# A change to a kernel

A Trainium2 kernel in raw Bass. Each change is traced through the code before it is run; then its result is given, and at the end why.

## The inputs

From the reference program:

~~~python
kernel_name = 'mk_adaln_d2_jaxref_r8_8f4403'
~~~

The reference program's inputs, by name, type and shape:

~~~text
L0_attn_x: float32 [2, 1024, 128]
L0_attn_w_qkv: float32 [384, 128]
L0_attn_w_proj: float32 [128, 128]
L0_attn_b_proj: float32 [128]
L0_attn_lambda_q1: float32 [4]
L0_attn_lambda_k1: float32 [4]
L0_attn_lambda_q2: float32 [4]
L0_attn_lambda_k2: float32 [4]
L0_attn_sub_norm_w: float32 [8]
L0_ffn_Wqkv: float32 [6, 128, 3072]
L0_ffn_q_scale: float32 [6, 64]
L0_ffn_k_scale: float32 [6, 64]
L0_ffn_Wo: float32 [6, 1024, 128]
L0_ffn_ln_g: float32 [6, 128]
L0_ffn_ln_b: float32 [6, 128]
L0_ffn_W1: float32 [6, 128, 682]
L0_ffn_b1: float32 [6, 682]
L0_ffn_W2: float32 [6, 341, 128]
L0_ffn_b2: float32 [6, 128]
L0_c: float32 [2, 128]
L0_wmod: float32 [128, 768]
L1_attn_Wq: float32 [128, 1024]
L1_attn_Wk: float32 [128, 1024]
L1_attn_Wv: float32 [128, 1024]
L1_attn_Wo: float32 [1024, 128]
L1_attn_bo: float32 [128]
L1_ffn_router_indices: int32 [256, 2]
L1_ffn_routing_weights: float32 [256, 8]
L1_ffn_gate_up_proj: float32 [8, 128, 256]
L1_ffn_gate_up_proj_bias: float32 [8, 256]
L1_ffn_down_proj: float32 [8, 128, 128]
L1_ffn_down_proj_bias: float32 [8, 128]
L1_c: float32 [2, 128]
L1_wmod: float32 [128, 768]
~~~

## The kernel

This version passes the check below. Parts that the changes do not touch are left out, as marked.

~~~python
from contextlib import ExitStack
import numpy as np
import concourse.bass as bass
from concourse import mybir
ALU = mybir.AluOpType
ACT = mybir.ActivationFunctionType
AX = mybir.AxisListType
F32 = mybir.dt.float32
BF16 = mybir.dt.bfloat16
I32 = mybir.dt.int32
ds = bass.ds
P = 128
D = 128
BATCHES, N = 2, 1024
TILES_PER_BATCH = N // P
# ... lines 16 to 18 left out
HEADS_B, DH, W = 16, 64, 32
# ... lines 20 to 25 left out
GROUPS = BATCHES * N // GROUP
HEADS_A, HD_A = 16, 4
VD_A = 2 * HD_A
MAPS = BATCHES * HEADS_A * 2
# ... lines 30 to 35 left out
TERMS = 6
TERMS_Q = ("hi", "hi", "mid", "mid", "hi", "lo")
TERMS_K = ("hi", "mid", "hi", "mid", "lo", "hi")
RING = 4
PAIRS_A = MAPS // 2
# ... lines 41 to 44 left out
ROUTED = 256
# ... lines 46 to 49 left out
    half = np.arange(0, DH, 2, dtype=np.float32)
# ... lines 51 to 66 left out
    before = np.where(k >= a, 0.0, -1e30)
# ... lines 68 to 74 left out
def layer_norm(nc, tag, res, src, dst, scale, shift, groups, width, eps, update=None, staggered=False):
    mean_mat, ident = res["mean_mat"], res["ident"]
    chunks = width // P
    with nc.cleanup_on_exit(), ExitStack() as ctx:
        def sb(name, shape, dt=F32):
            return ctx.enter_context(nc.sbuf_tensor(tag + name, shape, dt))
        def sem(name):
            return nc.alloc_semaphore(tag + name)
# ... lines 83 to 102 left out
        def _(pe):
# ... lines 104 to 108 left out
            for n in range(len(groups)):
# ... lines 110 to 118 left out
                for c in range(chunks):
                    last_mm = pe.matmul(ps_spread[n % 2][:, P * c:P * c + P], inv_sd[n % 2][:, c:c + 1].to_broadcast([P, P]), ident[:], start=True, stop=True)
                last_mm.then_inc(spread_ready, 1)
        @block.scalar
        def _(act):
# ... lines 124 to 131 left out
        def _(dve):
# ... lines 133 to 139 left out
            def centre(n):
# ... lines 141 to 144 left out
                dve.tensor_tensor(centred[n % 2][:], src[:, at:at + width], ps_mean[n % 2][:, 0:width], ALU.subtract).then_inc(centred_ready, 1)
# ... lines 146 to 165 left out
def load_and_modulate(nc, res, x_in, consts_in, c_in, wmod_in):
    x, ident, mod = res["x"], res["ident"], res["mod"]
    with nc.cleanup_on_exit(), ExitStack() as ctx:
        def sb(name, shape, dt=F32):
            return ctx.enter_context(nc.sbuf_tensor("p_" + name, shape, dt))
        def sem(name):
            return nc.alloc_semaphore("p_" + name)
# ... lines 173 to 195 left out
        def _(sp):
            sp.dma_start(ident[:], consts_in["ident"]).then_inc(ident_in, 16)
# ... lines 198 to 205 left out
        def _(pool):
# ... lines 207 to 215 left out
        def _(act):
# ... lines 217 to 223 left out
        def _(pe):
            pe.wait_ge(ident_in, 16)
            pe.wait_ge(x_loaded, 16)
            for n in range(GROUPS):
                if n >= 2:
                    pe.wait_ge(held, n - 1)
                for c in range(4):
                    last_mm = pe.transpose(ps_x[n % 2][:, P * c:P * c + P], tokens[:, 4 * n + c, :], ident[:])
# ... lines 232 to 238 left out
        def _(dve):
# ... lines 240 to 246 left out
            dve.tensor_copy(res["ident_b"][:], ident[:]).then_inc(steps, 1)
# ... lines 248 to 261 left out
def project_maps(nc, res, h, ins):
    ident = res["ident"]
    terms_q, terms_k, v_aug = res["terms_q"], res["terms_k"], res["v_aug"]
    with nc.cleanup_on_exit(), ExitStack() as ctx:
        def sb(name, shape, dt=F32):
            return ctx.enter_context(nc.sbuf_tensor("q_" + name, shape, dt))
        def sem(name):
            return nc.alloc_semaphore("q_" + name)
# ... lines 270 to 298 left out
        def _(sp):
# ... lines 300 to 306 left out
            for i, (to, names) in enumerate(((terms_q, TERMS_Q), (terms_k, TERMS_K))):
                rows = to.rearrange("(b m) (d t) n -> t b (m d) n", b=BATCHES, t=TERMS)
# ... lines 309 to 311 left out
                for t, name in enumerate(names):
                    for b in range(BATCHES):
                        sp.dma_start(rows[t, b], split[name][i][:, b * N:b * N + N]).then_inc(terms_out, 16)
            sp.wait_ge(terms_out, 16 * 2 * TERMS * BATCHES)
        @block.gpsimd
        def _(pool):
            pool.memset(v_aug[:], 1.0).then_inc(ones_set, 1)
        @block.tensor
        def _(pe):
            pe.wait_ge(loaded, 32)
            for i in range(4):
                last_mm = pe.transpose(ps_w[:, i, :], w_rows[:, i, :], ident[:])
# ... lines 324 to 340 left out
        def _(act):
            for G in range(2 * GROUPS):
# ... lines 343 to 345 left out
                act.activation(split["hi"][i][:, cols], ps_qk[G % 2][:], ACT.Copy).then_inc(hi_ready, 1)
                act.wait_ge(rest_ready, G + 1)
                act.activation(split["mid"][i][:, cols], rest[G % 2][:], ACT.Copy).then_inc(mid_ready, 1)
            act.wait_ge(ones_set, 1)
            for n in range(GROUPS):
                act.wait_ge(v_ready, n + 1)
                act.activation(v_aug[:, 4 * n:4 * n + 4, :, 0:VD_A], ps_v[n % 2][:].rearrange("p c (h e) -> p c h e", e=VD_A), ACT.Copy).then_inc(v_held, 1)
# ... lines 353 to 355 left out
        def _(dve):
            dve.wait_ge(w_turned, 1)
            dve.tensor_copy(w_t[:], ps_w[:, 0:3, :]).then_inc(w_held, 1)
            for G in range(2 * GROUPS):
# ... lines 360 to 364 left out
                dve.tensor_tensor(rest[G % 2][:], ps_qk[G % 2][:], split["hi"][i][:, cols], ALU.subtract).then_inc(rest_ready, 1)
                dve.wait_ge(mid_ready, G + 1)
                dve.tensor_tensor(split["lo"][i][:, cols], rest[G % 2][:], split["mid"][i][:, cols], ALU.subtract).then_inc(lo_ready, 1)
# ... lines 368 to 370 left out
            dve.tensor_reduce(lam_sums[:], lam_products[:], AX.X, ALU.add).then_inc(lam_steps, 1)
            dve.wait_ge(exps_ready, 1)
            dve.tensor_tensor(res["minus_lam"][:], lam_exps[:, 1:2], lam_exps[:, 0:1], ALU.subtract).then_inc(lam_steps, 1)
# ... lines 374 to 378 left out
def join_maps(nc, res):
    x, joined, head_mean, ident = res["x"], res["joined"], res["head_mean"], res["ident"]
    with nc.cleanup_on_exit(), ExitStack() as ctx:
        def sb(name, shape, dt=F32):
            return ctx.enter_context(nc.sbuf_tensor("j_" + name, shape, dt))
        def sem(name):
            return nc.alloc_semaphore("j_" + name)
# ... lines 386 to 423 left out
        def _(pool):
            pool.memset(eps[:], EPS_A * SHRINK * SHRINK).then_inc(eps_set, 1)
        @block.vector
        def _(dve):
# ... lines 428 to 457 left out
                dve.tensor_tensor(x[:, at:at + GROUP], x[:, at:at + GROUP], gated[n % 2][:], ALU.add).then_inc(x_ready, 1)
            invert(0)
            for n in range(GROUPS):
                join(n)
                if n + 1 < GROUPS:
                    invert(n + 1)
                keep(n)
                dve.wait_ge(kept_spread, n + 1)
                if n >= 2:
                    dve.wait_ge(y_ready, n - 1)
                dve.tensor_tensor(normed[n % 2][:], diff[n % 2][:], ps_kept[:], ALU.mult).then_inc(normed_ready, 1)
                if n >= 1:
                    update(n - 1)
            update(GROUPS - 1)
        @block.scalar
        def _(act):
            def widen(n):
                act.wait_ge(inv_ready, n + 1)
                if n >= 2:
                    act.wait_ge(inv_spread, n - 1)
                act.activation(inv_wide[n % 2][:].rearrange("p s c h e -> p (s c h) e"),
                               inv[n % 2][:].rearrange("p s c h -> p (s c h)").unsqueeze(2).to_broadcast([P, 2 * CH * HEADS_A, VD_A]), ACT.Copy).then_inc(inv_widened, 1)
            act.wait_ge(eps_set, 1)
            widen(0)
            for n in range(GROUPS):
                b = n // 2
                act.wait_ge(clipped_ready, n + 1)
                if n >= 2:
                    act.wait_ge(ms_ready, n - 1)
                act.activation(square[n % 2][:], clipped[n % 2][:], ACT.Square, scale=SHRINK).then_inc(square_ready, 1)
                if n + 1 < GROUPS:
                    widen(n + 1)
                act.wait_ge(ms_ready, n + 1)
                if n >= 2:
                    act.wait_ge(inv_rms_ready, n - 1)
                act.activation(rms[n % 2][:], ps_ms[:], ACT.Sqrt, bias=eps[:, 0:1]).then_inc(rms_ready, 1)
                act.wait_ge(y_ready, n + 1)
                if n >= 2:
                    act.wait_ge(x_ready, n - 1)
                act.activation(gated[n % 2][:], ps_y[:], ACT.Identity, scale=res["mod"][:, 0, 2, b:b + 1], bias=res["gated_bias"][:, b:b + 1]).then_inc(gated_ready, 1)
        @block.tensor
        def _(pe):
            head_column = head_mean[:, ::VD_A]
            def denominators_of(n):
                b, lo = n // 2, (n % 2) * GROUP
                if n >= 1:
                    pe.wait_ge(inv_ready, n)
                for side in range(2):
                    for c in range(CH):
                        last_mm = pe.matmul(ps_den[:, side, c, :], joined[b][:, 1, side, lo + P * c:lo + P * c + P], head_column, start=True, stop=True)
                last_mm.then_inc(den_turned, 1)
                pe.wait_ge(inv_widened, n + 1)
                if n >= 1:
                    pe.wait_ge(mean_ready, n)
                for side in range(2):
                    for c in range(CH):
                        last_mm = pe.matmul(ps_inv[:, side, P * c:P * c + P], inv_wide[n % 2][:, side, c].rearrange("p h e -> p (h e)"),
                                            ident[:], start=True, stop=True)
                last_mm.then_inc(inv_spread, 1)
            denominators_of(0)
            for n in range(GROUPS):
                if n + 1 < GROUPS:
                    denominators_of(n + 1)
                pe.wait_ge(square_ready, n + 1)
                if n >= 1:
                    pe.wait_ge(kept_ready, n)
                for c in range(CH):
                    last_mm = pe.matmul(ps_ms[:, c, :], square[n % 2][:, P * c:P * c + P], head_column, start=True, stop=True)
                last_mm.then_inc(ms_ready, 1)
                pe.wait_ge(kept_ready, n + 1)
                if n >= 1:
                    pe.wait_ge(normed_ready, n)
                for c in range(CH):
                    last_mm = pe.matmul(ps_kept[:, P * c:P * c + P], kept[n % 2][:, c].rearrange("p h e -> p (h e)"),
                                        ident[:], start=True, stop=True)
                last_mm.then_inc(kept_spread, 1)
                pe.wait_ge(normed_ready, n + 1)
                if n >= 1:
                    pe.wait_ge(gated_ready, n)
# ... lines 537 to 542 stand in the diff
        def pb(name, shape, dt=F32):
            return ctx.enter_context(nc.psum_tensor("a_" + name, shape, dt))
        def sem(name):
            return nc.alloc_semaphore("a_" + name)
# ... lines 547 to 582 stand in the diff
            def operands(p):
                slot = p % RING
                for side in range(2):
                    for copy in range(2):
                        lo = group(side, copy)
                        sp.dma_start(q_op[slot][lo:lo + ROWS, :], terms_q[2 * p + side]).then_inc(operands_in[slot], 16)
# ... lines 589 to 601 stand in the diff
                sp.wait_ge(out_held, p + 1)
                for side in range(2):
                    for half in range(2):
                        for kind in range(2):
                            lo = group(side, half) + VD_A * kind
                            sp.dma_start(joined[b][at:at + VD_A, kind, side, 512 * half:512 * half + 512],
                                         outT[p % 2][lo:lo + VD_A, :]).then_inc(out_sent[p % 2], 16)
            for p in range(RING - 1):
                sp.wait_ge(ones_set, p + 1)
                operands(p)
            rows(0)
            for p in range(PAIRS_A):
# ... lines 614 to 626 stand in the diff
        @block.gpsimd
# ... lines 628 to 653 stand in the diff
            def max_scores_of(u):
                p, qt, side = u // UNITS, u % UNITS // 2, u % 2
                slot = p % RING
                if u % UNITS == 0:
# ... lines 658 to 742 stand in the diff
    y, z, ident, ident_b, mean_mat = res["y"], res["z"], res["ident"], res["ident_b"], res["mean_mat"]
    rope_base, band, inner_tile = res["rope_base"], res["band"], res["inner_tile"]
    PAIRS = HEADS_B // 2
    with nc.cleanup_on_exit(), ExitStack() as ctx:
        def sb(name, shape, dt=F32):
            return ctx.enter_context(nc.sbuf_tensor("b_" + name, shape, dt))
        def pb(name, shape, dt=F32):
            return ctx.enter_context(nc.psum_tensor("b_" + name, shape, dt))
        def sem(name):
            return nc.alloc_semaphore("b_" + name)
        w_qkv = sb("w_qkv", [P, 2 * 3 * INNER])
        w_o = sb("w_o", [P, PAIRS, D])
        w_1 = sb("w_1", [P, 2 * MLP])
        w_2 = sb("w_2", [P, 3, D])
        bias_1 = sb("bias_1", [P, 6])
        vecs = sb("vecs", [P, 3])
        head_scale = sb("head_scale", [P, 4, DH])
        rope = sb("rope", [P, 2 * 4 * TILES_PER_BATCH, DH])
        xs = [sb(f"xs{i}", [P, P]) for i in range(2)]
        square_q = sb("square_q", [P, INNER])
        square_k = sb("square_k", [P, INNER])
        rot_q = sb("rot_q", [P, HEADS_B, DH])
        rot_k = sb("rot_k", [P, HEADS_B, DH])
        turned_q = sb("turned_q", [P, HEADS_B, DH])
        turned_k = sb("turned_k", [P, HEADS_B, DH])
        norm2 = sb("norm2", [P, 2 * HEADS_B])
        unused = sb("unused", [P, 1])
        norm = sb("norm", [P, 2 * HEADS_B])
        floored = sb("floored", [P, 2 * HEADS_B])
        inv_norm = sb("inv_norm", [P, 2 * HEADS_B])
        qT = sb("qT", [P, PAIRS, P])
        kT = [sb(f"kT{i}", [P, PAIRS, 2, W + P]) for i in range(2)]
        v = [sb(f"v{i}", [P, INNER]) for i in range(2)]
        v_edge = [sb(f"v_edge{i}", [P, INNER]) for i in range(2)]
        probs = sb("probs", [P, HEADS_B, 2, W])
        row_max = sb("row_max", [P, HEADS_B])
        row_sum = sb("row_sum", [P, HEADS_B])
        inv_sum = sb("inv_sum", [P, HEADS_B])
        packed = sb("packed", [P, HEADS_B, W])
        probsT = sb("probsT", [P, HEADS_B, P])
        edgeT = sb("edgeT", [P, HEADS_B, W])
        ones = sb("ones", [P, HEADS_B])
        outT = sb("outT", [P, PAIRS, P])
        centred = sb("centred", [P, GROUP])
        square_z = sb("square_z", [P, GROUP])
        sd = sb("sd", [P, GROUP // P])
        inv_sd = sb("inv_sd", [P, GROUP // P])
        scaled = sb("scaled", [P, GROUP])
        xn = sb("xn", [P, 2, GROUP])
        gelu = sb("gelu", [P, 3, GROUP])
        gated = sb("gated", [P, 3, GROUP])
        psQ = pb("psQ", [P, INNER])
        psK = pb("psK", [P, INNER])
        psS = pb("psS", [P, INNER])
        psD = [pb(f"psD{i}", [P, 512]) for i in range(2)]
        ps_gate = [psQ[:, 0:512], psQ[:, 512:1024], psK[:, 0:512]]
        ps_up = [psK[:, 512:1024], psS[:, 0:512], psS[:, 512:1024]]
        ps_norm = [psS[:, 512:1024], psD[1][:]]
        ps_y = [psD[0][:], psK[:, 0:512]]
        zeroed = sem("zeroed")
        w_qkv_in = sem("w_qkv_in")
        w_o_in = sem("w_o_in")
        scales_in = sem("scales_in")
        w_mlp_in = sem("w_mlp_in")
        rope_ready = sem("rope_ready")
        xs_ready = sem("xs_ready")
        q_ready = sem("q_ready")
        k_ready = sem("k_ready")
        v_half = sem("v_half")
        v_held = sem("v_held")
        v_edge_in = sem("v_edge_in")
        square_q_ready = sem("square_q_ready")
        square_k_ready = sem("square_k_ready")
        norm2_ready = sem("norm2_ready")
        norm_ready = sem("norm_ready")
        floored_ready = sem("floored_ready")
        inv_norm_ready = sem("inv_norm_ready")
        parts_q_ready = sem("parts_q_ready")
# ... lines 821 to 833 left out
        exp_ready = sem("exp_ready")
# ... lines 835 to 860 left out
        T8 = TILES_PER_BATCH
        LAST = DEPTH - 1
        TABLES = 4 * T8
        def tile_at(b, s, lag):
            return (b * T8 + s - lag) % TILES if isinstance(s, int) else b * T8 + s - lag
        def column(t):
            return t * P + t // T8 + 1
        def first_half(l, b):
            return isinstance(l, int) and l == 0 and b == 0
        def stream(eng, step, middle=None, mlp=None):
            def half(l, b, first=False):
                step(l, b, 0, 0, (0,) if first else (0, 1, 2))
                at = l * TILES + b * T8
                if first:
# ... lines 875 to 879 left out
                if mlp and not first:
                    mlp(l - 1 + b, 1 - b, at + 2, at)
                with eng.Fori(1, T8 // 2) as turn:
# ... lines 883 to 897 left out
        def _(sp):
            def load_qkv(l, slot):
                at = slot * 3 * INNER
# ... lines 901 to 921 left out
            def step(l, b, s, par, lags, ahead=None):
                if 0 in lags:
                    T = l * TILES + b * T8 + s
# ... lines 925 to 946 left out
        def _(pool):
# ... lines 948 to 956 left out
            for b in range(BATCHES):
                pool.memset(y[64:P, column(b * T8):column(b * T8) + 1], 0.0).then_inc(zeroed, 1)
# ... lines 959 to 961 left out
            def tables(l):
                pool.wait_ge(scales_in, 16 * 6 * (l + 1))
                for i in range(4):
                    pool.tensor_tensor(rope[:, ds(l % 2 * TABLES + i * T8, T8), :], rope_base[:, i],
                                       head_scale[:, i:i + 1, :].to_broadcast([P, T8, DH]), ALU.mult).then_inc(rope_ready, 1)
# ... lines 967 to 969 left out
            def step(l, b, s, par, lags, ahead=None):
                T = l * TILES + b * T8 + s
# ... lines 972 to 980 left out
                if 2 in lags:
# ... lines 982 to 990 left out
                    for j in (2, 3):
                        rows = slice(W * j, W * j + W)
                        pool.tensor_tensor(probsT[W * j - W:W * j, :, rows], packed[rows], ones[rows].unsqueeze(2).to_broadcast([W, HEADS_B, W]),
                                           ALU.mult).then_inc(high_back_ready, 1)
                        pool.wait_ge(high_back_ready, 2 * (T - 2) + j - 1)
                if 0 in lags:
# ... lines 997 to 1000 left out
                    elif 2 in lags:
                        pool.wait_ge(y_ready, GROUPS * l + 2 * b - 2)
                    add(rot_q, turned_q, parts_q_ready, sum_q_ready)
                    tokens_of((b * T8 + s + 1) % TILES, 1 - par)
# ... lines 1005 to 1016 left out
        def _(act):
# ... lines 1018 to 1029 left out
            def step(l, b, s, par, lags, ahead=None):
                T = l * TILES + b * T8 + s
                if 1 in lags:
                    act.wait_ge(scores_ready, T - 1)
                    act.wait_ge(kT_held, 4 * (T - 1))
                    act.activation(kT[1 - par][:, :, :, 0:W].rearrange("p a s k -> p (a s) k"),
                                   kT[par][:, :, :, P:P + W].rearrange("p a s k -> p (a s) k"),
                                   ACT.Copy, scale=inner_tile[:, ds(tile_at(b, s, 1), 1)]).then_inc(kT_old, 1)
                    for half in range(2):
                        act.wait_ge(qT_half, 2 * (T - 1) + half + 1)
                        act.activation(qT[:, 4 * half:4 * half + 4, :].rearrange("p a b -> p (a b)"), psD[half][:], ACT.Copy).then_inc(qT_held, 1)
                if 2 in lags:
                    act.wait_ge(packed_ready, T - 1)
                    act.wait_ge(out_half, 2 * (T - 2))
                    act.activation(edgeT[P - W:P], packed[0:W], ACT.Copy).then_inc(low_back_ready, 1)
                    act.activation(probsT[0:W, :, W:2 * W], packed[W:2 * W], ACT.Copy).then_inc(low_back_ready, 1)
# ... lines 1046 to 1049 left out
                if 1 in lags:
                    for half in range(2):
                        act.wait_ge(kT_half, 2 * (T - 1) + half + 1)
                        for side in range(2):
                            rows = slice(64 * side, 64 * side + 64)
                            act.activation(kT[1 - par][rows, 4 * half:4 * half + 4, side, W:W + P],
                                           psD[half][rows, :].rearrange("p (a b) -> p a b", b=P), ACT.Copy).then_inc(kT_held, 1)
# ... lines 1057 to 1062 left out
                def out_copy(half):
                    act.wait_ge(wo_ready, T - 2)
                    act.wait_ge(out_half, 2 * (T - 2) + half + 1)
                    act.activation(outT[:, 4 * half:4 * half + 4, :].rearrange("p a b -> p (a b)"), psD[half][:], ACT.Copy).then_inc(outT_held, 1)
                if 1 in lags:
                    act.activation(unused[:], res["eps"][:, 0:1], ACT.Exp)
                if 2 in lags:
                    out_copy(0)
                if 1 in lags:
                    act.wait_ge(shifted_ready, T)
                    act.activation(probs[:], probs[:], ACT.Exp, scale=QK_SCALE).then_inc(exp_ready, 1)
                if 2 in lags:
                    out_copy(1)
# ... lines 1076 to 1078 left out
                if 0 in lags:
# ... lines 1080 to 1082 left out
                    for half in range(2):
                        act.wait_ge(v_half, 2 * T + half + 1)
                        act.activation(v[par][:, 512 * half:512 * half + 512], psD[half][:], ACT.Copy).then_inc(v_held, 1)
# ... lines 1086 to 1099 left out
        def _(pe):
# ... lines 1101 to 1112 left out
            def spread(l, b, n):
                pe.wait_ge(inv_sd_ready, l * GROUPS + 2 * b + n + 1)
                for c in range(GROUP // P):
                    last_mm = pe.matmul(ps_norm[n][:, P * c:P * c + P], inv_sd[:, c:c + 1].to_broadcast([P, P]), ident[:], start=True, stop=True)
                last_mm.then_inc(spread_ready, 1)
            def step(l, b, s, par, lags, ahead=None):
                T = l * TILES + b * T8 + s
# ... lines 1120 to 1122 left out
                def turn(src, unit, held, done):
                    pe.wait_ge(unit, T)
                    for half in range(2):
                        if held is not None:
                            pe.wait_ge(held, 2 * (T - 1) + half + 1)
                        for pair in range(4 * half, 4 * half + 4):
                            last_mm = pe.transpose(psD[half][:, P * (pair % 4):P * (pair % 4) + P],
                                                   src[:, 2 * pair:2 * pair + 2, :].rearrange("p a b -> p (a b)"), ident[:])
# ... lines 1131 to 1151 left out
                if 1 in lags:
                    if 2 in lags:
                        pe.wait_ge(z_ready, T - 2)
                    for half in range(2):
                        pe.matmul(psS[:, 512 * half:512 * half + 512].rearrange("p (a b) -> p a b", b=2 * W), ident_b[:],
# ... lines 1157 to 1168 left out
                if 2 in lags:
# ... lines 1170 to 1178 left out
                    for half in range(2):
                        for pair in range(4 * half, 4 * half + 4):
                            for side in range(2):
                                head = 2 * pair + side
                                rows = slice(64 * side, 64 * side + 64)
                                at = P * (pair % 4)
                                pe.matmul(psD[half][rows, at:at + P], v[par][:, DH * head:DH * head + DH], probsT[:, head, :],
                                          start=(pair % 4 == 0), stop=False, skip_group_check=True)
                        for pair in range(4 * half, 4 * half + 4):
                            for side in range(2):
                                head = 2 * pair + side
                                rows = slice(64 * side, 64 * side + 64)
                                at = P * (pair % 4)
                                last_mm = pe.matmul(psD[half][rows, at:at + W], v_edge[par][:, DH * head:DH * head + DH], edgeT[:, head, :],
                                                    start=False, stop=True, skip_group_check=True)
                        last_mm.then_inc(out_half, 1)
                if ahead:
# ... lines 1196 to 1198 left out
                    mean(ahead[0], ahead[1], 0, ahead[2] - T8 // 2)
                if 0 in lags:
                    for half in range(2):
                        if 2 in lags:
                            pe.wait_ge(outT_held, 2 * (T - 2) + half + 1)
                        elif 1 in lags:
# ... lines 1205 to 1209 left out
                if 2 in lags:
# ... lines 1211 to 1217 left out
                    for pair in range(PAIRS):
                        last_mm = pe.matmul(psS[:, 0:P], w_o[:, pair, :], outT[:, pair, :], start=(pair == 0), stop=(pair == PAIRS - 1))
# ... lines 1220 to 1256 left out
        def _(dve):
            dve.wait_ge(zeroed, 10)
            def centre(l, b, n):
# ... lines 1260 to 1264 left out
                dve.tensor_tensor(centred[:], z[:, at:at + GROUP], ps_norm[n], ALU.subtract).then_inc(centred_ready, 1)
# ... lines 1266 to 1275 left out
            def step(l, b, s, par, lags, ahead=None):
                T = l * TILES + b * T8 + s
                def rotary_cos(ps, rot, parts, halfT, tab):
                    dve.wait_ge(halfT, 2 * T)
                    dve.tensor_tensor(rot[:], ps[:].rearrange("p (h d) -> p h d", d=DH),
                                      rope[:, ds(l % 2 * TABLES + tab * T8 + s, 1), :].to_broadcast([P, HEADS_B, DH]), ALU.mult).then_inc(parts, 1)
                def rotary_sin(ps, turned, parts, tab):
                    swapped = ps[:].rearrange("p (h s d) -> p h s d", s=2, d=DH // 2)[:, :, ::-1, :]
                    table = rope[:, ds(l % 2 * TABLES + (tab + 1) * T8 + s, 1), :].to_broadcast([P, HEADS_B, DH]).rearrange("p h (s d) -> p h s d", s=2)
                    dve.tensor_tensor(turned[:].rearrange("p h (s d) -> p h s d", s=2), swapped, table, ALU.mult).then_inc(parts, 1)
                def squared_norm(squares, squared, lo):
                    dve.wait_ge(squared, T + 1)
                    dve.tensor_reduce(norm2[:, lo:lo + HEADS_B], squares[:].rearrange("p (h d) -> p h d", d=DH), AX.X, ALU.add).then_inc(norm2_ready, 1)
# ... lines 1289 to 1296 left out
                if 1 in lags:
                    dve.wait_ge(scores_ready, T)
                    scores = psS[:].rearrange("p (h k) -> p h k", k=2 * W)
                    dve.tensor_reduce(row_max[:], scores, AX.X, ALU.max).then_inc(max_ready, 1)
# ... lines 1301 to 1306 left out
                if 1 in lags:
# ... lines 1308 to 1310 left out
                    rows = probs[:].rearrange("p h c k -> p h (c k)")
                    dve.tensor_tensor(rows, scores, row_max[:].unsqueeze(2).to_broadcast([P, HEADS_B, 2 * W]), ALU.subtract).then_inc(shifted_ready, 1)
# ... lines 1313 to 1317 left out
                if 1 in lags:
                    dve.wait_ge(exp_ready, T)
                    dve.tensor_reduce(row_sum[:], rows, AX.X, ALU.add).then_inc(sum_ready, 1)
# ... lines 1321 to 1334 left out
                if 1 in lags:
# ... lines 1336 to 1341 left out
                    for j in range(P // W):
                        rows = slice(W * j, W * j + W)
                        dve.transpose(probsT[rows, :, rows], probs[rows, :, 1, :]).then_inc(probsT_ready, 1)
                        if j == 0 and ahead:
                            scale(ahead[0], ahead[1], 0)
                elif ahead:
# ... lines 1348 to 1372 left out
def linear_attention(nc, res, h, wts, before):
    x, ident, causal, mod = res["x"], res["ident"], res["causal"], res["mod"]
    PAIRS = HEADS_C // 2
    AUG = DH + 1
    with nc.cleanup_on_exit(), ExitStack() as ctx:
        def sb(name, shape, dt=F32):
            return ctx.enter_context(nc.sbuf_tensor("c_" + name, shape, dt))
        def pb(name, shape, dt=F32):
            return ctx.enter_context(nc.psum_tensor("c_" + name, shape, dt))
        def sem(name):
            return nc.alloc_semaphore("c_" + name)
# ... lines 1384 to 1402 left out
        with nc.Block() as loads:
            @loads.sync
            def _(sp):
# ... lines 1406 to 1412 left out
        ps_out = [pb(f"ps_out{i}", [P, 512]) for i in range(2)]
# ... lines 1414 to 1450 left out
        def _(pool):
# ... lines 1452 to 1463 left out
        def _(pe):
            def step(eng, turn, par, lags, steady):
                g = 2 * turn + par
                prev = 1 - par
                for j in range(4):
# ... lines 1469 to 1495 left out
                    if 1 in lags:
# ... lines 1497 to 1503 left out
                        for pair in (2 * j, 2 * j + 1):
                            lo = 2 * AUG * (pair % 2)
                            eng.matmul(ps_out[j % 2][:, lo:lo + 2 * AUG], qT[prev][:, pair, :],
                                       state[prev][:, pair].rearrange("p s e -> p (s e)"), start=True, stop=False, skip_group_check=True)
                            for side in range(2):
                                last_mm = eng.matmul(ps_out[j % 2][:, lo + AUG * side:lo + AUG * side + AUG], products[j % 2][:, 2 * (pair % 2) + side, :],
                                                     v[prev][:, 2 * pair + side, :], start=False, stop=True, skip_group_check=True)
                        last_mm.then_inc(out_ready, 1)
                    if 2 in lags:
# ... lines 1513 to 1515 left out
                        for i in range(2):
                            last_mm = eng.transpose(ps_turn[:, P * i:P * i + P],
                                                    attn[par][:, 4 * j + 2 * i:4 * j + 2 * i + 2, :].rearrange("p a b -> p (a b)"), ident[:])
                        last_mm.then_inc(turned, 1)
                if 1 in lags:
# ... lines 1521 to 1523 left out
                    for half in range(2):
                        eng.wait_ge(attn_ready, 4 * (g - 1) + 3 + half)
                        for head in range(8):
                            pair, side = divmod(head, 2)
                            lo = DH * (8 * half + head)
                            last_mm = eng.matmul(ps_out[half][DH * side:DH * side + DH, AUG * pair:AUG * pair + AUG],
# ... lines 1530 to 1540 left out
        def _(act):
            act.wait_ge(ones_set, 2)
            def step(eng, turn, par, lags, steady):
                g = 2 * turn + par
                for j in range(4):
                    if 0 in lags and j == 3:
                        if steady:
                            eng.wait_ge(state_ready, 2 * (g - 1))
                        for half in range(2):
                            eng.wait_ge(proj_ready, 8 * g + 7 + half)
                            eng.activation(v[par][:, 8 * half:8 * half + 8, 0:DH], ps_proj[half][:].rearrange("p (h e) -> p h e", e=DH), ACT.Copy).then_inc(v_held, 1)
                    if 2 in lags:
                        eng.wait_ge(turned, 4 * (g - 2) + j + 1)
                        eng.wait_ge(wo_ready, g - 2)
                        eng.activation(attnT[:, 2 * j:2 * j + 2, :].rearrange("p a b -> p (a b)"), ps_turn[:], ACT.Copy).then_inc(attnT_held, 1)
# ... lines 1556 to 1562 left out
        def _(dve):
# ... lines 1564 to 1566 left out
            def normalise(eng, T, j, par):
                eng.wait_ge(out_ready, 4 * T + j + 1)
                sums = ps_out[j % 2][:, 0:4 * AUG].rearrange("p (h e) -> p h e", e=AUG)
# ... lines 1570 to 1573 left out
            def step(eng, turn, par, lags, steady):
# ... lines 1575 to 1581 left out
                for j in range(4):
# ... lines 1583 to 1591 left out
                    if 0 in lags and j < 3:
# ... lines 1593 to 1598 left out
                        for half in range(2):
# ... lines 1600 to 1603 left out
                            elif j == 1:
                                for side in range(2):
                                    rows = slice(DH * side, DH * side + DH)
                                    eng.tensor_scalar(kT[par][rows, cols, side, :], ps_proj[half][rows, :].rearrange("p (a b) -> p a b", b=P),
# ... lines 1608 to 1610 left out
                if 1 in lags:
                    normalise(eng, T, 3, prev)
                    for half in range(2):
                        eng.wait_ge(state_ready, 2 * T + half + 1)
                        for side in range(2):
                            rows = slice(DH * side, DH * side + DH)
                            to = state[prev][rows, 4 * half:4 * half + 4, side, :]
                            eng.tensor_tensor(to, to, ps_out[half][rows, 0:4 * AUG].rearrange("p (a e) -> p a e", e=AUG), ALU.add).then_inc(state_added, 1)
            peeled(step)(dve)
def experts(nc, res, h, wts, before):
    x, ident = res["x"], res["ident"]
    PARTS = ROUTED // P
    tokens = slice(1, 1 + ROUTED)
    with nc.cleanup_on_exit(), ExitStack() as ctx:
        def sb(name, shape, dt=F32):
            return ctx.enter_context(nc.sbuf_tensor("d_" + name, shape, dt))
        def pb(name, shape, dt=F32):
            return ctx.enter_context(nc.psum_tensor("d_" + name, shape, dt))
        def sem(name):
            return nc.alloc_semaphore("d_" + name)
# ... lines 1631 to 1635 left out
        chosen_i = sb("chosen_i", [P, PARTS, TOP_K], I32)
        chosen = sb("chosen", [P, PARTS, TOP_K])
        router = sb("router", [P, PARTS, EXPERTS])
        numbers = sb("numbers", [P, EXPERTS])
        picked = sb("picked", [P, PARTS, TOP_K, EXPERTS])
        weight = sb("weight", [P, PARTS, EXPERTS])
# ... lines 1642 to 1650 left out
        with nc.Block() as loads:
            @loads.sync
            def _(sp):
# ... lines 1654 to 1663 left out
        ps_out = pb("ps_out", [P, ROUTED])
# ... lines 1665 to 1684 left out
        def _(pool):
# ... lines 1686 to 1695 left out
        def _(pe):
            pe.wait_ge(loaded, 64)
            for i in range(2):
                last_mm = pe.transpose(ps_small[:, EXPERTS * i:EXPERTS * i + EXPERTS], bias_rows[:, i::2], ident[0:EXPERTS, 0:EXPERTS])
            last_mm.then_inc(small_turned, 1)
            def expert_in(e):
# ... lines 1702 to 1708 left out
                if e == 0:
                    pe.wait_ge(router_steps, 2 * PARTS * TOP_K)
                for c in range(PARTS):
                    last_mm = pe.matmul(ps_weight[s][:, P * c:P * c + P], weight[:, c, e:e + 1].to_broadcast([P, P]), ident[:], start=True, stop=True)
# ... lines 1713 to 1716 left out
            for c in range(PARTS):
                last_mm = pe.transpose(ps_small[0:EXPERTS, P * c:P * c + P], weight[:, c, :], ident[:])
# ... lines 1719 to 1722 left out
            pe.matmul(ps_out[:], bias_out[:], weightT[:], start=True, stop=False)
            for e in range(EXPERTS):
                pe.wait_ge(inter_ready, e + 1)
                pe.matmul(ps_out[:], w_out[:, e, :], inter[e % 2][:], start=False, stop=(e == EXPERTS - 1)).then_inc(out_ready, 1)
# ... lines 1727 to 1729 left out
        def _(act):
# ... lines 1731 to 1736 left out
        def _(dve):
# ... lines 1738 to 1742 left out
            for k in range(TOP_K):
                for c in range(PARTS):
# ... lines 1745 to 1772 left out
            dve.scalar_tensor_tensor(out=x[:, tokens], in0=ps_out[:], scalar=res["mod"][:, 1, 5, 0:1], in1=x[:, tokens],
                                     op0=ALU.mult, op1=ALU.add).then_inc(x_ready, 1)
def store(nc, res, out):
    x, ident = res["x"], res["ident"]
    with nc.cleanup_on_exit(), ExitStack() as ctx:
        rows = [ctx.enter_context(nc.sbuf_tensor(f"o_rows{n}", [P, 4, D], F32)) for n in range(GROUPS)]
# ... lines 1779 to 1784 left out
        def _(pe):
            for n in range(GROUPS):
                for c in range(4):
                    at = group_column(n) + P * c
                    last_mm = pe.transpose(ps_rows[n][:, c, :], x[:, at:at + P], ident[:])
                last_mm.then_inc(turned, 1)
        @block.vector
        def _(dve):
            for n in range(GROUPS):
                dve.wait_ge(turned, n + 1)
                dve.tensor_copy(rows[n][:], ps_rows[n][:]).then_inc(held, 1)
        @block.sync
        def _(sp):
            for n in range(GROUPS):
                b, lo = n // 2, (n % 2) * GROUP
                sp.wait_ge(held, n + 1)
                sp.dma_start(out[b, lo:lo + GROUP, :].rearrange("(c p) d -> p c d", p=P), rows[n][:]).then_inc(sent, 16)
            sp.wait_ge(sent, 16 * GROUPS)
def build(nc, ins, consts, out):
    terms_q = nc.dram_tensor("terms_q", [MAPS, HD_A * TERMS, N], BF16).ap()
    terms_k = nc.dram_tensor("terms_k", [MAPS, HD_A * TERMS, N], BF16).ap()
    with ExitStack() as ctx:
        def sb(name, shape, dt=F32):
            return ctx.enter_context(nc.sbuf_tensor(name, shape, dt))
        res = {
            "x": sb("x", [P, STATE]), "y": sb("y", [P, STATE]), "z": sb("z", [P, STATE]),
            "mod": sb("mod", [P, 2, 6, BATCHES]),
            "ident": sb("ident", [P, P]), "ident_b": sb("ident_b", [P, P], BF16),
# ... lines 1813 to 1820 left out
        with ExitStack() as inner:
            def sb_a(name, shape, dt=F32):
                return inner.enter_context(nc.sbuf_tensor(name, shape, dt))
# ... lines 1824 to 1848 left out
def shape_constants():
    same = np.kron(np.eye(HEADS_A), np.ones((VD_A, VD_A)))
    return {
        "ident": np.eye(P, dtype=np.float32),
# ... lines 1853 to 1872 left out
~~~

## The check

Each version is built for the chip and then run in the instruction-level simulator with its race detector on. The run must end, and the outputs must be finite and agree with the reference within bounds. A version can fail by a data race, a semaphore race, a deadlock, NaN or inf, wrong values, a read of memory that it has not written, or a refusal by the build. The simulator fills memory that was never written with NaN and refuses most reads of bytes that still belong to an earlier tile.

## Change 1, to the kernel above

~~~diff
--- before.py
+++ after.py
@@ -537,6 +537,7 @@
                 pe.matmul(ps_y[:], res["w_proj"][:], normed[n % 2][:], start=True, stop=True).then_inc(y_ready, 1)
 def attention_maps(nc, res):
     terms_q, terms_k, v_aug, joined, ident = res["terms_q"], res["terms_k"], res["v_aug"], res["joined"], res["ident"]
+    ident_b = res["ident_b"]
     with nc.cleanup_on_exit(), ExitStack() as ctx:
         def sb(name, shape, dt=F32):
             return ctx.enter_context(nc.sbuf_tensor("a_" + name, shape, dt))
@@ -547,36 +548,52 @@
         T8 = TILES_PER_BATCH
         ROWS = HD_A * TERMS
         UNITS = 2 * T8
-        LEAD = 6
+        LEAD = 9
         HALVES = 4 * T8
+        PARTS = 2 * T8
         SLOTS = 18
         EXPS = exp_of(HALVES * PAIRS_A - 1) + 1
+        WARM = 24
+        WARM_SLOTS = (8,)
         q_op = [sb(f"q_op{i}", [P, N], BF16) for i in range(RING)]
         k_op = [sb(f"k_op{i}", [P, N], BF16) for i in range(RING)]
         expT = sb("expT", [P, SLOTS * 512])
-        minus_max = [sb(f"minus_max{i}", [P, UNITS]) for i in range(2)]
-        max_hi = [sb(f"max_hi{i}", [UNITS, P], BF16) for i in range(2)]
-        max_lo = [sb(f"max_lo{i}", [UNITS, P], BF16) for i in range(2)]
+        minus_max = [sb(f"minus_max{i}", [P, 2, 2, T8]) for i in range(2)]
+        max_hi = [sb(f"max_hi{i}", [P, 2, T8], BF16) for i in range(2)]
+        max_rows = [sb(f"max_rows{i}", [4 * T8, P], BF16) for i in range(2)]
         outT = [sb(f"outT{i}", [P, 512]) for i in range(2)]
         ps_max = [pb(f"ps_max{i}", [P, N]) for i in range(2)]
         ps_scoresT = pb("ps_scoresT", [P, 3 * 512])
         ps_out = pb("ps_out", [P, 512])
-        ps_row = ps_max[1][0:UNITS, 0:P]
+        ps_row = ps_scoresT[0:4 * T8, 1024:1024 + P]
         ones_set = sem("ones_set")
         operands_in = [sem(f"operands_in{i}") for i in range(RING)]
         max_scores = sem("max_scores")
         max_taken = sem("max_taken")
-        row_turned = sem("row_turned")
         max_hi_ready = sem("max_hi_ready")
         max_lo_ready = sem("max_lo_ready")
+        row_turned = sem("row_turned")
+        row_held = sem("row_held")
         row_in = [sem(f"row_in{i}") for i in range(RING)]
         scoresT_ready = sem("scoresT_ready")
         exp_ready = sem("exp_ready")
-        pv_done = sem("pv_done")
+        part_weighed = sem("part_weighed")
         out_held = sem("out_held")
         out_sent = [sem(f"out_sent{i}") for i in range(2)]
         def group(side, copy):
             return 32 * (2 * side + copy)
+        def slot_of_unit(u):
+            i = u - UNITS - LEAD
+            return 4 * (i // 3) + 1 + i % 3
+        turn_at = {}
+        for p in range(1, PAIRS_A):
+            turn_at[(slot_of_unit(UNITS * p + UNITS - 1) + 4) // 2 * 2 + 1] = p
+        part_at, w = {}, 0
+        for e in range(5, EXPS):
+            if w < 3 * (e // 4) + e % 4 - 3 and not (e - 1 in part_at and w % PARTS == 0):
+                part_at[e] = w
+                w += 1
+        left_over = range(w, PARTS * PAIRS_A)
         block = ctx.enter_context(nc.Block())
         @block.sync
         def _(sp):
@@ -589,13 +606,11 @@
                         sp.dma_start(k_op[slot][lo:lo + ROWS, :], terms_k[2 * p + side]).then_inc(operands_in[slot], 16)
             def rows(p):
                 slot = p % RING
-                sp.wait_ge(max_hi_ready, p + 1)
-                sp.wait_ge(max_lo_ready, p + 1)
+                sp.wait_ge(row_held, p + 1)
                 for side in range(2):
                     for copy in range(2):
                         lo = group(side, copy) + ROWS
-                        sp.dma_start(q_op[slot][lo:lo + 1, :], max_hi[p % 2][T8 * side:T8 * side + T8, :]).then_inc(row_in[slot], 16)
-                        sp.dma_start(q_op[slot][lo + 1:lo + 2, :], max_lo[p % 2][T8 * side:T8 * side + T8, :]).then_inc(row_in[slot], 16)
+                        sp.dma_start(q_op[slot][lo:lo + 2, :], max_rows[p % 2][2 * T8 * side:2 * T8 * side + 2 * T8, :]).then_inc(row_in[slot], 16)
             def store(p):
                 b, head = divmod(p, HEADS_A)
                 at = VD_A * head
@@ -614,13 +629,13 @@
                 if p == 0:
                     sp.wait_ge(ones_set, RING)
                 else:
-                    sp.wait_ge(pv_done, T8 * p)
+                    sp.wait_ge(part_weighed, PARTS * p)
                 if p + RING - 1 < PAIRS_A:
                     operands(p + RING - 1)
+                if p + 1 < PAIRS_A:
+                    rows(p + 1)
                 if p >= 1:
                     store(p - 1)
-                if p + 1 < PAIRS_A:
-                    rows(p + 1)
             store(PAIRS_A - 1)
             for done in out_sent:
                 sp.wait_ge(done, 128 * PAIRS_A // 2)
@@ -628,26 +643,39 @@
         def _(pool):
             for t in k_op:
                 pool.memset(t[:], 1.0).then_inc(ones_set, 1)
+            for p in range(PAIRS_A):
+                pool.wait_ge(max_taken, UNITS * (p + 1))
+                if p >= 2:
+                    pool.wait_ge(max_lo_ready, p - 1)
+                pool.tensor_copy(max_hi[p % 2][:], minus_max[p % 2][:, :, 0, :]).then_inc(max_hi_ready, 1)
+                pool.wait_ge(max_hi_ready, p + 1)
+                pool.tensor_tensor(minus_max[p % 2][:, :, 1, :], minus_max[p % 2][:, :, 0, :], max_hi[p % 2][:], ALU.subtract).then_inc(max_lo_ready, 1)
         @block.scalar
         def _(act):
+            def row_copy(p):
+                act.wait_ge(row_turned, p + 1)
+                if p >= 2:
+                    act.wait_ge(row_in[(p - 2) % RING], 64 * ((p - 2) // RING + 1))
+                act.activation(max_rows[p % 2][:], ps_row, ACT.Copy).then_inc(row_held, 1)
             def out_copy(p):
-                act.wait_ge(pv_done, T8 * (p + 1))
+                act.wait_ge(part_weighed, PARTS * (p + 1))
                 if p >= 2:
                     act.wait_ge(out_sent[p % 2], 128 * (p // 2))
                 act.activation(outT[p % 2][:], ps_out[:], ACT.Copy).then_inc(out_held, 1)
-            copied = 0
+            row_copy(0)
             for e in range(EXPS):
                 first = 3 * (e // 2) + 2 * (e % 2)
                 size = min(2 - e % 2, HALVES * PAIRS_A - first)
                 end = first + size
+                if e in turn_at:
+                    row_copy(turn_at[e])
                 act.wait_ge(scoresT_ready, end)
                 if end > SLOTS:
-                    act.wait_ge(pv_done, (end - 1 - SLOTS) // 4 + 1)
+                    act.wait_ge(part_weighed, 2 * ((end - 1 - SLOTS) // 4 + 1))
                 to, at = 512 * (first % SLOTS), 512 * (first % 3)
                 act.activation(expT[:, to:to + 512 * size], ps_scoresT[:, at:at + 512 * size], ACT.Exp, scale=SCALE_A).then_inc(exp_ready, 1)
-                if end >= HALVES * (copied + 1) + 8:
-                    out_copy(copied)
-                    copied += 1
+                if e in part_at and part_at[e] % PARTS == PARTS - 1:
+                    out_copy(part_at[e] // PARTS)
             out_copy(PAIRS_A - 1)
         @block.tensor
         def _(pe):
@@ -658,85 +686,72 @@
                     pe.wait_ge(operands_in[slot], 128 * (p // RING + 1))
                 if u >= 2:
                     pe.wait_ge(max_taken, u - 1)
-                if u % UNITS == 1 and p >= 1:
-                    pe.wait_ge(max_lo_ready, p)
                 for half in range(2):
                     lo = group(side, half)
                     last_mm = pe.matmul(ps_max[u % 2][:, 512 * half:512 * half + 512], q_op[slot][lo:lo + ROWS, P * qt:P * qt + P],
                                         k_op[slot][lo:lo + ROWS, 512 * half:512 * half + 512], start=True, stop=True)
                 last_mm.then_inc(max_scores, 1)
-                if u % UNITS == 0 and p >= 1:
-                    turn_row(p - 1)
             def turn_row(p):
-                pe.wait_ge(max_taken, UNITS * (p + 1))
-                pe.transpose(ps_row, minus_max[p % 2][:], ident[:]).then_inc(row_turned, 1)
-            def scores(p, kt, side, place):
-                slot = p % RING
-                for half in range(2):
-                    n = HALVES * p + 4 * kt + place + half
+                pe.wait_ge(max_lo_ready, p + 1)
+                pe.transpose(ps_row, minus_max[p % 2][:].rearrange("p s k t -> p (s k t)"), ident[:]).then_inc(row_turned, 1)
+            def scores(e):
+                first = 3 * (e // 2) + 2 * (e % 2)
+                for n in range(first, min(first + 2 - e % 2, HALVES * PAIRS_A)):
+                    p, kt, side, half = n // HALVES, n % HALVES // 4, 1 - n % 4 // 2, n % 2
+                    slot = p % RING
                     lo = group(side, half)
-                    if n >= 3:
-                        pe.wait_ge(exp_ready, exp_of(n - 3) + 1)
+                    if n % HALVES == 0:
+                        pe.wait_ge(row_in[slot], 64 * (p // RING + 1))
                     pe.matmul(ps_scoresT[:, 512 * (n % 3):512 * (n % 3) + 512], k_op[slot][lo:lo + ROWS + 2, P * kt:P * kt + P],
                               q_op[slot][lo:lo + ROWS + 2, 512 * half:512 * half + 512], start=True, stop=True).then_inc(scoresT_ready, 1)
-            def weigh(p, kt, part):
+            def weigh(w):
+                p, kt, part = w // PARTS, w % PARTS // 2, w % 2
                 b, head = divmod(p, HEADS_A)
                 n = HALVES * p + 4 * kt
                 if part == 0:
                     pe.wait_ge(exp_ready, exp_of(n + 3) + 1)
-                    if kt == 0 and p >= 1:
-                        pe.wait_ge(out_held, p)
+                if w % PARTS == 0 and p >= 1:
+                    pe.wait_ge(out_held, p)
                 for place, (side, half) in enumerate(((1, 0), (1, 1), (0, 0), (0, 1))):
                     lo = group(side, half)
                     at = 512 * ((n + place) % SLOTS) + 256 * part
                     last_mm = pe.matmul(ps_out[lo:lo + 32, 256 * part:256 * part + 256], v_aug[:, b * T8 + kt, head, :], expT[:, at:at + 256],
                                         start=(kt == 0 and part == 0), stop=(kt == T8 - 1), skip_group_check=True)
-                if part == 1:
-                    last_mm.then_inc(pv_done, 1)
-            for u in range(UNITS + LEAD):
+                last_mm.then_inc(part_weighed, 1)
+            def warm():
+                for _ in range(WARM):
+                    pe.matmul(ps_scoresT[:, 0:512], ident_b[:], k_op[0][:, 0:512], start=True, stop=True)
+            for u in range(UNITS + 2):
                 max_scores_of(u)
-            for p in range(PAIRS_A):
-                pe.wait_ge(row_in[p % RING], 128 * (p // RING + 1))
-                for kt in range(T8):
-                    u = UNITS * (p + 1) + LEAD + 2 * kt
-                    if u < UNITS * PAIRS_A:
-                        max_scores_of(u)
-                    elif u == UNITS * PAIRS_A:
-                        turn_row(PAIRS_A - 1)
-                    scores(p, kt, 1, 0)
-                    if kt >= 2:
-                        weigh(p, kt - 2, 0)
-                    elif p >= 1:
-                        weigh(p - 1, T8 - 2 + kt, 0)
-                    if u < UNITS * PAIRS_A:
-                        max_scores_of(u + 1)
-                    scores(p, kt, 0, 2)
-                    if kt >= 2:
-                        weigh(p, kt - 2, 1)
-                    elif p >= 1:
-                        weigh(p - 1, T8 - 2 + kt, 1)
-            for kt in (T8 - 2, T8 - 1):
-                weigh(PAIRS_A - 1, kt, 0)
-                weigh(PAIRS_A - 1, kt, 1)
+            turn_row(0)
+            for u in range(UNITS + 2, UNITS + LEAD):
+                max_scores_of(u)
+            pe.wait_ge(row_held, 1)
+            u = UNITS + LEAD
+            for e in range(EXPS):
+                if e % 4 and u < UNITS * PAIRS_A:
+                    max_scores_of(u)
+                    u += 1
+                if e >= 2:
+                    pe.wait_ge(exp_ready, e - 1)
+                if e in WARM_SLOTS:
+                    warm()
+                if e in turn_at:
+                    turn_row(turn_at[e])
+                    pe.wait_ge(row_held, turn_at[e] + 1)
+                scores(e)
+                if e in part_at:
+                    weigh(part_at[e])
+            for w in left_over:
+                weigh(w)
         @block.vector
         def _(dve):
-            def row_out(p):
-                dve.wait_ge(row_turned, p + 1)
-                if p >= 2:
-                    dve.wait_ge(row_in[(p - 2) % RING], 128 * ((p - 2) // RING + 1))
-                dve.tensor_copy(max_hi[p % 2][:], ps_row).then_inc(max_hi_ready, 1)
-                dve.wait_ge(max_hi_ready, p + 1)
-                dve.tensor_tensor(max_lo[p % 2][:], ps_row, max_hi[p % 2][:], ALU.subtract).then_inc(max_lo_ready, 1)
             for u in range(UNITS * PAIRS_A):
                 p, qt, side = u // UNITS, u % UNITS // 2, u % 2
                 dve.wait_ge(max_scores, u + 1)
                 if u % UNITS == 0 and p >= 2:
                     dve.wait_ge(row_turned, p - 1)
-                at = T8 * side + qt
-                dve.tensor_reduce(minus_max[p % 2][:, at:at + 1], ps_max[u % 2][:], AX.X, ALU.max, negate=True).then_inc(max_taken, 1)
-                if u % UNITS == 0 and p >= 1:
-                    row_out(p - 1)
-            row_out(PAIRS_A - 1)
+                dve.tensor_reduce(minus_max[p % 2][:, side, 0, qt:qt + 1], ps_max[u % 2][:], AX.X, ALU.max, negate=True).then_inc(max_taken, 1)
 def exp_of(n):
     return 2 * (n // 3) + (n % 3 == 2)
 def local_blocks(nc, res, wts):
~~~

### Trace

1. The diff, in order.
- `attention_maps` takes `ident_b`. LEAD goes 6→9, and PARTS=16, WARM=24 and WARM_SLOTS=(8,) are new.
- `minus_max` becomes [P,2,2,8], `max_hi` [P,2,8], and `max_rows` [32,P] replaces `max_lo`. `ps_row` moves to bank 2 of `ps_scoresT`.
- `row_held` is new, and `part_weighed` replaces `pv_done`. Tables `turn_at` and `part_at` are new.
- SP: `rows` waits on `row_held`, makes four two-row DMAs, and runs before `store`.
- Pool makes hi and lo. ACT does `row_copy`, and `out_copy` follows `part_at`.
- PE is one loop over e with turns, warm matmuls and parts. DVE only reduces.

2. Constants. PAIRS_A=32, UNITS=16, HALVES=32, so there are 1024 halves. `exp_of(1023)`=682 and EXPS=683. The last e=682 has first=1023 and size 1. PSUM: `ps_max` 4 banks, `ps_scoresT` 3, `ps_out` 1, total 8 as before. SBUF: `max_hi` shrinks by more than `minus_max` grows, so no sum is needed.

3. Who writes `minus_max` before the transpose reads all 32 columns? DVE writes k=0. Pool writes k=1 after `max_taken` 16(p+1). `turn_row` waits `max_lo_ready` p+1. The Pool subtract waits `max_hi_ready` p+1, as the Trainium skill's GPSIMD page asks of dependent Pool instructions. Pool operands are all SBUF. Output [32,128] fits `ps_row`. Closed.

4. Reuse of `minus_max[p%2]`. DVE at u=16p, p≥2, waits `row_turned` p-1, so turn(p-2) is complete, and it followed both Pool operations of p-2. Pool's k=1 write for p follows `max_taken` 16(p+1), hence that same turn. `max_hi` rewriting waits `max_lo_ready` p-1. Closed.

5. Row layout. Transposed rows are (s,k,t). For side 1, `max_rows[16:32]` holds eight k=0 rows, then eight k=1 rows. The destination q_op rows lo+24 and lo+25 take 1024 elements each, so hi lands first and lo second. ACT rounds k=0 to bf16, the value Pool stored in `max_hi`, and k=1 is the fp32 remainder. The DMA pairs [2,1024] with [16,128]; counts agree at 2048. The old one paired [1,1024] with [8,128]. Could the split mis-address? The Trainium skill's DMA page warns of SBUF patterns with later dims stepping partitions; the written patterns each keep partitions in dim 0, and how the builder matches them is not shown. This stays a small residue.

6. `row_in`: four DMAs make 64 per use, and both ACT and PE wait 64·(k+1). rows(p+4) cannot be issued before row_copy(p+4), long after those waits pass. `max_rows[p%2]` is rewritten only after `row_in` of p-2 is full. Closed.

7. Score banks. At e, PE waits `exp_ready` e-1, so exp e-2 is complete. Even e uses banks 0 and 1, odd e bank 2, each last read by exp e-2. For turns: p=1, unit 31, i=6, slot 9, `turn_at[13]`. At e=13 exps 0..11 are done, exp 11 being the bank 2 reader; exp 12 may run on banks 0 and 1 only. PE then waits `row_held` 2 before scores(13). For p=31: i=486, slot 649, turn at 653, while half 992 starts at e=661. For p=1, half 32 starts at e=21. All keys are odd. No conflict.

8. Does the turn deadlock? PE at e=13 waits for ACT's row_copy(1), which stands after exp 12. Exp 12 has end=20 and needs `part_weighed` 2·(1//4+1)=2. Table: parts 0,1,2 at e=5,6,7; 3,4,5 at 9,10,11. So it is met. Generally exp e needs about 0.75e-6.5 parts while about 0.75e-4, less one at most for the skip, have been issued. For e=28: end=44, need 14; through e=28, 18 are issued. It moves on.

9. Part table across a pair. Part 15 is at e=25. At e=26 w=16 is held back because 25 is in `part_at`; part 16 goes at 27, 17 at 28, 18 at 29. ACT does out_copy(0) after exp 25, needing 16 parts, which PE issued at 25. Part 16 waits `out_held` 1, and ACT can reach it. Part 16 also needs exp_of(35)+1=24, met. The highest w at e=4a+r is 3a+r-4, whose needed exp is at most e-3. Parts 0 and 1 of a kt share the first wait.

10. SP order. Iteration p waits 16p parts (about e=21.3p+4), then operands(p+3), rows(p+1), store(p-1). rows(p+1) needs the turn near 21.3p+13, and scores of p+1 begin near 21.3p+21. out_copy(p+1) needs store(p-1), which stands behind rows(p+1), whose row_copy precedes that out_copy on ACT. Operands for unit 64 (e=53) need 16 parts, reached at e=25. No cycle. `q_op` and `k_op` rewriting for slot (p-1)%4 follows every weigh of p-1, hence its scores.

11. Prelude: units 0..17, then turn_row(0), which needs `max_taken` 16; DVE reaches that with no turn wait since p<2. Units 18..24 use `ps_max` only. PE waits `row_held` 1 before scores(0). SP's rows(0) follows `row_held` 1, and PE waits `row_in` at n=0. Later, unit 50 (e=34) needs DVE past u=48, which needs `row_turned` 2, done at e=13.

12. Warm at e=8: `exp_ready` 7 means exp 6, reader of bank 0 (n=9), is finished. Exp 7 reads bank 2. The matmuls write bank 0, which scores(8) overwrites with n=12 before `scoresT_ready` 14. `k_op[0]` is wholly written by memset, then partly by DMA; operands(4) wait for 16 parts, later on PE. `ident_b` is written by DVE in `load_and_modulate`. Both operands are bf16.

13. `ps_out`: the start flag falls on part 0 of kt=0 in each quadrant. Per the Trainium skill's PSUM page it clears the bank's bits there, so part 1 overwrites its own columns. expT reuse waits 2·(group+1) parts, both halves of the group.

14. End. At e=682 the bound gives w at most 508; the last parts fall to `left_over`, with out_copy(31) waiting 512. out_copy(30) rides on part 495, inside the table. Units: e%4≠0 occurs 512 times, above the 487 needed.

15. Weighing: no fault was found. The riskiest new access is `ps_row` inside the scores' bank 2, closed by `pe.wait_ge(exp_ready, e - 1)` and `pe.wait_ge(row_held, turn_at[e] + 1)`. The residue is the two-row DMA's pairing. The forecast is a pass.

Verdict before the run: it passes the check (chance of passing: 84 in 100).

### Result

The version passed the check.

## Why change 1 passed

A near version failed with a data race:

~~~text
PsumBankConflict: PSUM bank conflict (core 0): Activation READ(a_ps_out) and the earlier PE WRITE(a_ps_out) both use PSUM bank 7, partitions 0-31, and nothing orders them: the earlier instruction is PE instruction #308 and engine Activation is only synchronized with PE instructions through #300.
Prior Instruction I-4043 :  PE Matmult out=[dt.float32@a_ps_out_set+256:[[512, 32], [1, 256]]] in=[dt.float32@a_expT_set+6400:[[9216, 128], [1, 256]], dt.float32@v_aug_set+3584:[[8192, 128], [1, 32]]] start_tensor_calc=False stop_tensor_calc=True tile_size=(128, 32) tile_position=(0, 0) 
[cut]
~~~

From that version to this one (the hunks that bear on the fault; 3 others are left out):

~~~diff
--- before.py
+++ after.py
@@ -655,12 +658,9 @@
                     act.wait_ge(row_in[(p - 2) % RING], 64 * ((p - 2) // RING + 1))
                 act.activation(max_rows[p % 2][:], ps_row, ACT.Copy).then_inc(row_held, 1)
-            def out_copy(p, part):
-                act.wait_ge(part_weighed, PARTS * p + PARTS - 1 + part)
-                if p >= 2 and part == 0:
+            def out_copy(p):
+                act.wait_ge(part_weighed, PARTS * (p + 1))
+                if p >= 2:
                     act.wait_ge(out_sent[p % 2], 128 * (p // 2))
-                act.activation(outT[p % 2][:, 256 * part:256 * part + 256], ps_out[:, 256 * part:256 * part + 256], ACT.Copy).then_inc(out_held, 1)
-            def out_copy_of(w):
-                if w % PARTS >= PARTS - 2:
-                    out_copy(w // PARTS, w % PARTS - (PARTS - 2))
+                act.activation(outT[p % 2][:], ps_out[:], ACT.Copy).then_inc(out_held, 1)
             row_copy(0)
             for e in range(EXPS):
@@ -675,9 +675,7 @@
                 to, at = 512 * (first % SLOTS), 512 * (first % 3)
                 act.activation(expT[:, to:to + 512 * size], ps_scoresT[:, at:at + 512 * size], ACT.Exp, scale=SCALE_A).then_inc(exp_ready, 1)
-                if e in part_at:
-                    out_copy_of(part_at[e])
-            for w in range(PARTS * PAIRS_A):
-                if slot_of_part(w) >= EXPS:
-                    out_copy_of(w)
+                if e in part_at and part_at[e] % PARTS == PARTS - 1:
+                    out_copy(part_at[e] // PARTS)
+            out_copy(PAIRS_A - 1)
         @block.tensor
         def _(pe):
@@ -713,6 +711,6 @@
                 if part == 0:
                     pe.wait_ge(exp_ready, exp_of(n + 3) + 1)
-                if kt == 0 and p >= 1:
-                    pe.wait_ge(out_held, 2 * p - 1 + part)
+                if w % PARTS == 0 and p >= 1:
+                    pe.wait_ge(out_held, p)
                 for place, (side, half) in enumerate(((1, 0), (1, 1), (0, 0), (0, 1))):
                     lo = group(side, half)
~~~

The easiest place to break was PSUM bank 7, which is the whole of `ps_out`. PE writes it in two column halves and ACT reads it once per pair. The simulator checks conflicts by bank and partitions, and the PSUM skill page likewise guards by bank × quadrant, so disjoint columns do not help.

The near version waited `PARTS * p + PARTS - 1 + part`. For p=0, part=0 that is 15. ACT then copied columns 0 to 255 while part 15 was unordered against it. The printed matmul is that part: `a_ps_out_set+256` is the upper half, `v_aug_set+3584` is kt=7, and `a_expT_set+6400` is ring slot 12 (n=30) plus 256, on partitions 0-31. The message says ACT was synchronised through PE #300, and the write was #308.

The passing version waits `act.wait_ge(part_weighed, PARTS * (p + 1))`, so all 16 parts are complete before one copy of the whole bank. In the other direction, `if w % PARTS == 0 and p >= 1:` with `pe.wait_ge(out_held, p)` stops the next pair's first part until that copy is done. The `part_at` gap (part 15 at e=25, part 16 at e=27) only spaces the two; the waits give the order.

On a chip. No chip run of this version is shown, and a pass in the simulator leaves that open.

The trace in hindsight. The forecast was right. Step 9 decided it: out_copy(0) needs 16 parts and part 16 waits `out_held` 1. It worked this out as progress rather than as bank exclusion, and step 13 treated `ps_out` without naming the ACT read as a same-bank risk.

Step 3 overstates a page with "asks of dependent Pool instructions": the page asks for the wait where a different core wrote the partitions. Both Pool operations here start at partition 0, so each core reads its own; the wait is present anyway. The recounted slots, turns, parts and unit totals hold.

The pass settles step 5's doubt about the two-row DMA for the simulator only. No step rested on left-out lines except the origin of `ident_b`, whose printed copy supports it.

To carry over. When a PSUM accumulator's work or its copy-out is split by columns, check that the reader waits for every write to the whole bank and that the next group's first write waits for the reader; disjoint columns in one bank and quadrant are no protection.
